# A change to a kernel

A Trainium2 kernel in Tile. Each change is traced through the code before it is run; then its result is given, and at the end why.

## The inputs

From the reference program:

~~~python
kernel_name = 'mk_conv_seq_d4_conv_nchw192_4d2840'
~~~

The reference program's inputs, by name, type and shape:

~~~text
x: float32 [4, 192, 64, 64]
L0_conv_gamma1: float32 [192]
L0_conv_beta1: float32 [192]
L0_conv_gamma2: float32 [192]
L0_conv_beta2: float32 [192]
L0_conv_temperature: float32 [6, 1, 1]
L0_conv_w_qkv: float32 [576, 192]
L0_conv_w_proj: float32 [192, 192]
L0_conv_w_p: float32 [18, 192, 3, 3]
L0_conv_b_p: float32 [18]
L0_conv_w_d: float32 [192, 192, 3, 3]
L0_conv_w_fc1: float32 [192, 768]
L0_conv_b_fc1: float32 [768]
L0_conv_w_fc2: float32 [768, 192]
L0_conv_b_fc2: float32 [192]
L1_conv_g_w: float32 [96, 192]
L1_conv_g_b: float32 [96]
L1_conv_theta_w: float32 [96, 192]
L1_conv_theta_b: float32 [96]
L1_conv_phi_w: float32 [96, 192]
L1_conv_phi_b: float32 [96]
L1_conv_W_w: float32 [192, 96]
L1_conv_W_b: float32 [192]
L2_conv_n1g: float32 [192]
L2_conv_n1b: float32 [192]
L2_conv_qkv_w: float32 [576, 192]
L2_conv_qkv_b: float32 [576]
L2_conv_temp: float32 [6, 1, 1]
L2_conv_rpb: float32 [225, 6]
L2_conv_proj_w: float32 [192, 192]
L2_conv_proj_b: float32 [192]
L2_conv_hft_w: float32 [192, 1, 3, 3]
L2_conv_hft_b: float32 [192]
L2_conv_n2g: float32 [192]
L2_conv_n2b: float32 [192]
L2_conv_fc1_w: float32 [768, 192]
L2_conv_fc1_b: float32 [768]
L2_conv_sgn_g: float32 [384]
L2_conv_sgn_b: float32 [384]
L2_conv_sg_w: float32 [384, 1, 3, 3]
L2_conv_sg_b: float32 [384]
L2_conv_fc2_w: float32 [192, 384]
L2_conv_fc2_b: float32 [192]
L3_conv_w1: float32 [48, 192]
L3_conv_gamma: float32 [48]
L3_conv_beta: float32 [48]
L3_conv_running_mean: float32 [48]
L3_conv_running_var: float32 [48]
L3_conv_w2: float32 [1728, 48]
L3_conv_b2: float32 [1728]
L3_conv_bias: float32 [192]
~~~

## The kernel

This version passes the check below. Parts that the changes do not touch are left out, as marked.

~~~python
from contextlib import ExitStack
import numpy as np
import concourse.bass as bass
import concourse.tile as tile
from concourse import mybir
from concourse.masks import make_identity
from concourse._compat import with_exitstack
F32 = mybir.dt.float32
I32 = mybir.dt.int32
AF = mybir.ActivationFunctionType
ALU = mybir.AluOpType
AX = mybir.AxisListType
PSUM = bass.MemoryType.PSUM
DRAM = bass.MemoryType.DRAM
B, C, H, W = 4, 192, 64, 64
HW = H * W
P = 96
NCH = 8
CN = HW // NCH
HEADS = 6
NEG = -1.0e30
WP = 66
NT = 33
XNW = WP * WP + 4
MID = WP + 1
TROWS = 35 * 128
RING = 11
GATHER_STEPS = NT * 9 + 12
TAPS = [(0, 1), (2, 3), (4, 5), (6, 7), (8,)]
QN, G, EXTRA = 256, 4, 2
NQ, NG = HW // QN, HW // 128 // G
WS, STRIDE, PAD = 8, 6, 3
NWIN = 11
SW = STRIDE * NWIN + 2
WG = 4
# ... lines 36 to 48 left out
def conv_seq_kernel(ctx: ExitStack, tc: tile.TileContext, a, out: bass.AP):
    nc = tc.nc
    big = ctx.enter_context(tc.tile_pool(name="big", bufs=2))
    wpool = ctx.enter_context(tc.tile_pool(name="weights", bufs=1))
    stats = ctx.enter_context(tc.tile_pool(name="stats", bufs=2))
    dram = ctx.enter_context(tc.tile_pool(name="tables", bufs=1, space=DRAM))
# ... lines 55 to 62 left out
    V = {}
    at = 0
    for name, n in _V96:
        V[name] = v96[:, at : at + 2 * n].rearrange("p (k n) -> p k n", k=2)
        at += 2 * n
    for name in _V96_ONE:
        V[name] = v96[:, at : at + 1]
# ... lines 70 to 72 left out
    at = 0
    for name, m, n in _V128:
        V[name] = v128[:, at : at + m * n].rearrange("p (m n) -> p m n", m=m)
# ... lines 76 to 91 left out
    bias = const([128, 3, 2, WS * WS], "bias")
    N1 = 2 * WS - 1
    with tc.tile_pool(name="rpb", bufs=1) as rp:
# ... lines 95 to 107 left out
    ident = const([128, 128], "ident")
# ... lines 109 to 111 left out
    mean384 = const([128, 128], "mean384")
# ... lines 113 to 132 left out
    for c in range(0, 32, HEADS):
        n = min(HEADS, 32 - c)
        nc.sync.dma_start(out=sel6[P : P + HEADS, c : c + n], in_=ident[0:HEADS, 0:n])
    def folded(name, gamma, beta, bias_):
        n = a[name].shape[1]
        to = dram.tile([P, 2, n], F32, tag=f"scaled_{name}", name=f"scaled_{name}")
        b2 = const([128, n // 128], f"bias_{name}")
        with tc.tile_pool(name="fold", bufs=1) as fp, tc.tile_pool(name="foldps", bufs=1, space=PSUM) as pp:
            w = fp.tile([P, 2, n], F32, tag="w", name=f"w_{name}")
            nc.sync.dma_start(out=w, in_=a[name].rearrange("(k p) n -> p k n", p=P))
            p = pp.tile([128, n // 128], F32, tag="p", name=f"p_{name}")
# ... lines 144 to 148 left out
            nc.vector.tensor_tensor(b2, p, bias_.rearrange("p m n -> p (m n)"), ALU.add)
            for k in range(2):
                nc.vector.tensor_scalar_mul(w[:, k, :], w[:, k, :], gamma[:, k])
            nc.sync.dma_start(out=to, in_=w)
        return to, b2
    fc1_dram, fc1_bias = folded("fc1", V["l0_g2"], V["l0_b2"], V["l0_bfc1"])
    fc1b_dram, fc1b_bias = folded("fc1T", V["l2_n2g"], V["l2_n2b"], V["l2_fc1b"])
    with tc.tile_pool(name="foldq", bufs=1, space=PSUM) as pp:
        p = pp.tile([128, 2, 512], F32, tag="p", name="p_qkv")
        n = 3 * C // 2
        for u in range(2):
            for k in range(2):
                nc.tensor.matmul(
                    p[P : P + 1, u, 0:n], lhsT=V["l2_n1b"][:, k], rhs=qkvT[:P, k, bass.ts(u, n)], start=k == 0, stop=k == 1
                )
        row = qkvT[P : P + 1, 1, :].rearrange("p (u n) -> p u n", u=2)
        nc.vector.tensor_tensor(row, row, p[P : P + 1, :, 0:n], ALU.add)
        for k in range(2):
            nc.vector.tensor_scalar_mul(qkvT[:P, k, :], qkvT[:P, k, :], V["l2_n1g"][:, k])
    def diagonals(name, w, m, taps, pool):
        p = w.shape[0]
        t = pool.tile([p, m, len(taps), p], F32, tag=f"diag_{name}", name=f"diag_{name}")
        for k in range(m):
            for j, tap in enumerate(taps):
                nc.gpsimd.tensor_scalar_mul(t[:, k, j, :], ident[:p, :p], w[:, k, tap : tap + 1])
        return t
    outb = const([P, 2], "outb")
    with tc.tile_pool(name="outb", bufs=1, space=PSUM) as pp:
        p = pp.tile([P, 2], F32, tag="outb", name="pob")
        for h in range(2):
            nc.tensor.matmul(p[:, h : h + 1], lhsT=wW[:, bass.ts(h, P)], rhs=V["l1_gb"], start=True, stop=True)
        nc.vector.tensor_tensor(outb, p, V["l1_Wb"].rearrange("p k n -> p (k n)"), ALU.add)
    tables = []
    with tc.tile_pool(name="zero", bufs=1) as zp:
        zero = zp.tile([128, 4 * C], F32, tag="zero", name="zero")
        nc.gpsimd.memset(zero, 0.0)
        for i in range(2):
            t = dram.tile([TROWS, 4 * C], F32, tag=f"table{i}", name=f"table{i}")
            first, last = 2 * WP + 2, WP + 1 + NT * 128
            nc.sync.dma_start(out=t[0:128], in_=zero)
            nc.sync.dma_start(out=t[128:first], in_=zero[: first - 128])
            nc.sync.dma_start(out=t[last : last + 128], in_=zero)
            nc.sync.dma_start(out=t[last + 128 : TROWS], in_=zero[: TROWS - last - 128])
            tables.append(t)
    xn_drams = [dram.tile([P, 2, XNW], F32, tag=f"xnd{i}", name=f"xnd{i}") for i in range(2)]
    x_drams = [dram.tile([P, 2, HW], F32, tag=f"xd{i}", name=f"xd{i}") for i in range(2)]
    def variances(pv, sq, mean):
        m, n = sq.shape[1:]
        for k in range(m):
            for j in range(4):
                nc.tensor.matmul(
                    pv[32 * j : 32 * j + 32, :], lhsT=mean[:, 0:32], rhs=sq[:, k, bass.ts(j, n // 4)],
                    start=k == 0, stop=k == m - 1,
                )
# ... lines 203 to 207 left out
    MEAN, DIFFERENCE, SQUARE, VARIANCE, INVERSE = range(5)
    def layer_norm_steps(src, n, dst, sb, ps, name, affine=None, rows=None, tag="v", bufs=2, own=""):
        pm = ps.tile([128, 512], F32, tag="n", name=f"pm_{name}")[:P, :n]
        for k in range(2):
            nc.tensor.matmul(pm, lhsT=mean192, rhs=src[:, k, :], start=k == 0, stop=k == 1)
        yield MEAN
        d = sb.tile([P, 2, 512], F32, tag=f"ln_d{own}", name=f"d_{name}", bufs=bufs)[:, :, :n]
        dst = d if dst is None else dst
        nc.vector.tensor_tensor(d, src, pm.unsqueeze(1).to_broadcast([P, 2, n]), ALU.subtract)
        yield DIFFERENCE
        sq = sb.tile([P, 2, 512], F32, tag=f"ln_sq{own}", name=f"sq_{name}")[:, :, :n]
        nc.scalar.activation(sq, d, AF.Square)
        yield SQUARE
        pv = ps.tile([128, 512], F32, tag=tag, name=f"pv_{name}", bufs=1)[:, 0 : n // 4]
        variances(pv, sq, mean192)
        r = sb.tile([128, 128], F32, tag="ln_r", name=f"r_{name}", bufs=2)[:, 0 : n // 4]
        nc.scalar.activation(r, pv, AF.Sqrt, bias=eps)
        yield VARIANCE
        nc.vector.reciprocal(r, r)
        yield INVERSE
        pb = spread_quarters(r, n, P, ps, name)
        for k in range(2):
            of, to, r = d[:, k, :], dst[:, k] if rows else dst[:, k, :], pb
            if rows:
                of, r = (t.rearrange("p (r c) -> p r c", r=rows) for t in (of, r))
            if affine is None:
                nc.vector.tensor_tensor(to, of, r, ALU.mult)
            else:
                nc.vector.tensor_tensor(of, of, r, ALU.mult)
                nc.scalar.activation(to, of, AF.Identity, bias=affine[1][:, k], scale=affine[0][:, k])
        return dst
# ... lines 239 to 245 stand in the diff
    def layer_norm(*args, **kw):
# ... lines 247 to 253 stand in the diff
        idx = pool.tile([128, NT, 9], I32, name=f"idx_{b}", tag="idx")
        xn = big.tile([P, 2, XNW], F32, tag="x", name=f"xn_{b}")
        xnv = xn[:, :, 0 : WP * WP].rearrange("p k (r c) -> p k r c", r=WP)
        for k in range(2):
            nc.gpsimd.memset(xn[:, k, 0:MID], 0.0)
            nc.gpsimd.memset(xn[:, k, 65 * WP : XNW], 0.0)
            nc.gpsimd.memset(
                xn[:, k, 2 * WP - 1 : 65 * WP - 1].rearrange("p (r c) -> p r c", c=WP)[:, :, 0:2], 0.0
            )
            nc.gpsimd.memset(xnv[:, k, 64, 65:66], 0.0)
        with ExitStack() as s:
            sb = s.enter_context(tc.tile_pool(name="l0a", bufs=2))
            s1 = s.enter_context(tc.tile_pool(name="l0a1", bufs=1))
            ps = s.enter_context(tc.tile_pool(name="l0aps", bufs=2, space=PSUM))
            for i in range(NCH):
                xi = sb.tile([P, 2, CN], F32, tag="xi", name=f"xi_{b}_{i}")
                nc.sync.dma_start(out=xi, in_=given(b)[:, :, bass.ts(i, CN)])
                layer_norm(
# ... lines 272 to 279 stand in the diff
                nc.sync.dma_start(out=wp[:, k, :, 0:18], in_=a["wp"][P * k : P * k + P])
            bp = s1.tile([128, 1], F32, tag="bp", name=f"bp_{b}")
            nc.gpsimd.memset(bp, 0.0)
            for q in range(4):
                nc.sync.dma_start(out=bp[32 * q : 32 * q + 18, :], in_=a["bp"])
# ... lines 285 to 328 stand in the diff
            nc.vector.tensor_copy(fi, pos)
            nc.vector.tensor_copy(fl, fi)
            nc.vector.tensor_tensor(fr, fl, pos, ALU.is_gt)
            nc.vector.tensor_tensor(fl, fl, fr, ALU.subtract)
            nc.vector.tensor_tensor(fr, pos, fl, ALU.subtract)
            nc.vector.tensor_scalar(pos, fr, -1.0, 1.0, ALU.mult, ALU.add)
            nc.vector.scalar_tensor_tensor(
                fl[:, :, 0:9], fl[:, :, 0:9], float(WP), fl[:, :, 9:18], ALU.mult, ALU.add
            )
            nc.vector.tensor_scalar(idx, fl[:, :, 0:9], float(MID), None, ALU.add)
        return pos, fr, idx
    def gather(b, s, at, m2):
        table = tables[b % len(tables)]
        pos, fr, idx = at
        keep = s.enter_context(tc.tile_pool(name="l0k", bufs=1))
        wkT, wvT, wv, wprojT = (halves(n, keep) for n in ("wkT", "wvT", "wv", "wprojT"))
        def long(name):
            n = a[name].shape[1]
            lo, hi = (keep.tile([128, n], F32, tag=f"{name}_{i}", name=f"{name}_{i}_{b}") for i in range(2))
            nc.sync.dma_start(out=lo, in_=a[name][64:C])
            nc.sync.dma_start(out=hi[64:128], in_=a[name][0:64])
            return lo, hi
        wk_long, wv_long = long("wkT"), long("wvT")
# ... lines 352 to 356 left out
        sb = s.enter_context(tc.tile_pool(name="l0b", bufs=3))
        ps = s.enter_context(tc.tile_pool(name="l0bps", bufs=1, space=PSUM))
# ... lines 359 to 361 left out
        for taps in TAPS:
            acc = [ps.tile([128, 512], F32, tag=f"h{h}", name=f"h{h}_{b}_{taps[0]}") for h in range(2)]
            for t in range(NT):
                e = t * 128 + MID
                xo = sb.tile([128, 2, C], F32, tag="xo", name=f"xo_{b}_{t}_{taps[0]}")
                if len(taps) == 2:
                    tt = sb.tile([128, C], F32, tag="tt", name=f"ti_{b}_{t}_{taps[0]}")
                else:
                    tt = xo[:, 1, :]
                nc.sync.dma_start(out=tt, in_=table[e : e + 128, 3 * C : 4 * C])
                for j, tap in enumerate(taps):
                    gt = ring[:, count % RING]
                    count += 1
                    nc.gpsimd.indirect_dma_start(
                        out=gt.rearrange("p r q c -> p (r q c)"), out_offset=None, in_=table[:, :],
                        in_offset=bass.IndirectOffsetOnAxis(ap=idx[:, t, tap : tap + 1], axis=0),
                    )
                    row = sb.tile([128, 2, C], F32, tag="row", name=f"row_{b}_{t}_{tap}")
                    nc.scalar.activation(row, gt[:, :, 0, :], AF.Copy, scale=pos[:, t, 9 + tap : 10 + tap])
                    nc.vector.scalar_tensor_tensor(
                        row, gt[:, :, 1, :], fr[:, t, 9 + tap : 10 + tap], row, ALU.mult, ALU.add
                    )
                    nc.scalar.activation(xo[:, j, :], row[:, 0, :], AF.Copy, scale=pos[:, t, tap : tap + 1])
                    nc.vector.scalar_tensor_tensor(
                        xo[:, j, :], row[:, 1, :], fr[:, t, tap : tap + 1], xo[:, j, :], ALU.mult, ALU.add
                    )
                    if j + 1 < len(taps):
                        yield
                for m in range(3):
                    nc.tensor.matmul(
                        acc[m // 2][:, bass.ts(m % 2, C)], lhsT=xo.rearrange("p j c -> p (j c)")[:, bass.ts(m, 128)],
                        rhs=tt, start=t == 0 and m % 2 == 0, stop=t == NT - 1, skip_group_check=True,
                    )
                yield
            m = 3 * (taps[0] // 2)
            nc.scalar.copy(hs[:, m : m + 2, :], acc[0][:, 0 : 2 * C].rearrange("p (j c) -> p j c", c=C))
            nc.scalar.copy(hs[:, m + 2, :], acc[1][:, 0:C])
        att = keep.tile([P, 2, P], F32, name=f"att_{b}", tag="att")
        sb = s.enter_context(tc.tile_pool(name="l0c", bufs=1))
        pg = ps.tile([128, 512], F32, tag="h0", name=f"pg_{b}")[:P, 0 : 2 * C].rearrange("p (k o) -> p k o", k=2)
        for c in range(2):
            for m in range(14):
                rows = slice(0, 128 if m < 13 else 64)
                nc.tensor.matmul(
                    pg[:, c, :], lhsT=hs[rows, m, bass.ts(c, P)], rhs=wd[rows, m, :], start=m == 0 and c == 0,
                    stop=m == 13, skip_group_check=True,
                )
            yield
        ts = sb.tile([P, 2, C], F32, tag="ts", name=f"ts_{b}")
        nc.vector.tensor_copy(ts, pg)
        yield
# ... lines 413 to 419 left out
        sq = hs[:P, 0:4, :].rearrange("p (k m) c -> p k m c", k=2)
        for c in range(2):
            pu = ps.tile([128, 512], F32, tag=f"h{c}", name=f"pu_{b}_{c}")[:P, 0 : 2 * C].rearrange("p (m c) -> p m c", m=2)
            for m, (w, split) in enumerate(((wkT, wk_long), (wvT, wv_long))):
# ... lines 424 to 426 left out
                nc.vector.tensor_tensor(sq[:, c, m, :], pu[:, m, :], w[:, c, :], ALU.mult)
            yield
        pn = ps.tile([128, 512], F32, tag="h0", name=f"pn_{b}")[:P, 0:C]
        pv = ps.tile([128, 512], F32, tag="h1", name=f"pv_{b}")[:P, 0:2]
        for c in range(2):
            nc.tensor.matmul(pn, lhsT=ones[:P, :P], rhs=sq[:, c, 0, :], start=c == 0, stop=c == 1)
        for h in range(2):
            for c in range(2):
                nc.tensor.matmul(
                    pv[:, h : h + 1], lhsT=sq[:, c, 1, bass.ts(h, P)], rhs=ones[:P, 0:1], start=c == 0, stop=c == 1
# ... lines 437 to 439 left out
        yield
        for r, p in ((rv, pv), (rk, pn)):
# ... lines 442 to 474 left out
    def mlp0(b, m2, pool, sb, ps):
        fc1, fc2 = halves_of("fc1", fc1_dram, pool), thick("fc2", 6, pool)
        xs, xns, norms = {}, {}, {}
# ... lines 478 to 480 left out
        def load_normalized(i):
            xn = xns[i] = pool.tile([P, 2, 8, WP], F32, tag="xn", name=f"xb_{b}_{i}")
            r = (1 + 8 * i) * WP
            nc.sync.dma_start(out=xn.rearrange("p k r c -> p k (r c)"), in_=xn_drams[b % 2][:, :, r : r + 8 * WP])
        def attend(i):
            x, xn = xs[i], xns.pop(i)
# ... lines 487 to 497 left out
        def norm(i, upto=None):
# ... lines 499 to 555 left out
    def layer1(b, kv, beside):
        ph, gx = kv
        with ExitStack() as s:
            keep = s.enter_context(tc.tile_pool(name="l1", bufs=1))
            sb = s.enter_context(tc.tile_pool(name="l1a", bufs=2))
            ps = s.enter_context(tc.tile_pool(name="l1ps", bufs=2, space=PSUM))
            ps1 = s.enter_context(tc.tile_pool(name="l1ps1", bufs=1, space=PSUM))
            step = 0
            if beside is not None:
                beside = beside(s)
# ... lines 566 to 584 left out
            def score(i, g):
# ... lines 586 to 588 left out
                to = slot(i, g)
# ... lines 590 to 595 left out
            def negated_max(i):
# ... lines 597 to 599 left out
                pt = ps1.tile([128, 2, 128], F32, tag="a", name=f"mt_{b}_{i}")
# ... lines 601 to 659 left out
    def windows(b, oi, load_image):
        inside = slice(PAD, PAD + W)
        with ExitStack() as s:
            sb = s.enter_context(tc.tile_pool(name="l2a", bufs=2))
            s1 = s.enter_context(tc.tile_pool(name="l2a1", bufs=1))
            ps = s.enter_context(tc.tile_pool(name="l2aps", bufs=1, space=PSUM))
            ps2 = s.enter_context(tc.tile_pool(name="l2aps2", bufs=2, space=PSUM))
# ... lines 667 to 679 left out
            given, norms, xws, qws = {}, {}, {}, {}
# ... lines 681 to 684 left out
            def load(wr):
                r0, r1, at = new_rows(wr)
# ... lines 687 to 696 left out
            def shared(wr, i):
                to, of = sets[wr % 2][i], sets[1 - wr % 2][i]
# ... lines 699 to 733 left out
            def scores(wr, g):
                qw, ks = qws[wr], sets[wr % 2][2]
                p = ps.tile([128, 3, 512], F32, tag="s", name=f"s_{b}_{wr}_{g}")
                for w in range(WG):
                    of = min(WG * g + w, NWIN - 1)
                    for h in range(2):
                        for e in range(3):
                            rows = slice(32 * e, 32 * e + 32)
                            at = 128 * (w // 2) + 64 * h
# ... lines 743 to 758 left out
            def exponentials(wr, g, ex):
                nc.scalar.activation(ex, ex, AF.Exp)
                ex = ex.rearrange("p (e u) j -> p e u j", e=3)
                sums = sb.tile([128, WG // 2, HEADS], F32, tag="sums", name=f"es_{b}_{wr}_{g}")
# ... lines 763 to 768 left out
            def turned(wr, g, pair, given):
# ... lines 770 to 772 left out
                pv = ps2.tile([128, 512], F32, tag="a", name=f"v_{b}_{wr}_{g}_{pair}")
# ... lines 774 to 782 left out
                pt = ps2.tile([128, 512], F32, tag="a", name=f"t_{b}_{wr}_{g}_{pair}")
# ... lines 784 to 788 left out
            def outputs(wr, pair, wins, v, et, sums):
                if wins[0] == 0:
                    pos[wr] = ps.tile([128, 2, WS, W], F32, tag="o", name=f"o_{b}_{wr}")
                for i, w in enumerate(wins):
                    c0 = STRIDE * w - PAD
                    d0, d1 = max(0, -c0), min(WS, W - c0)
                    first, last = w == 0, w == NWIN - 1
                    to = pos[wr][:, :, :, c0 + d0 : c0 + d1]
# ... lines 797 to 804 left out
                    nc.tensor.matmul(
                        to[P : P + HEADS, 0], lhsT=sums[:, pair, :], rhs=pixels, start=first, stop=last,
                        skip_group_check=True,
                    )
            def collect(wr):
                top = STRIDE * wr - PAD
                po = pos.pop(wr)
                ot = ots[wr] = sb.tile([P + HEADS, 2, WS, W], F32, tag="ot", name=f"ot_{b}_{wr}")
                nc.scalar.copy(ot[:, 0], po[0 : P + HEADS, 0])
                nc.scalar.copy(ot[:P, 1], po[:P, 1])
                if wr > 0:
                    prev = ots.pop(wr - 1)
                    for of in ((slice(0, P + HEADS), 0), (slice(0, P), 1)):
                        to = ot[of + (slice(0, WS - STRIDE),)]
                        nc.gpsimd.tensor_add(to, to, prev[of + (slice(STRIDE, WS),)])
            def ended(wr):
                top = STRIDE * wr - PAD
                last = top + STRIDE if wr < NWIN - 1 else H
                d0, d1 = max(0, -top), last - top
                return d0, d1, (d1 - d0) * W, (top + d0) * W
            def inverses(wr):
                d0, d1, n, _ = ended(wr)
                q = n // 4
                of = ots[wr][P : P + HEADS, 0, d0:d1, :].rearrange("p r c -> p (r c)")
# ... lines 829 to 835 left out
            def finish(wr, h):
                d0, d1, n, at = ended(wr)
# ... lines 838 to 845 left out
            pos, ots, inv = {}, {}, {}
# ... lines 847 to 902 left out
    def strips(held):
        tiles = {}
        def get(i):
            if i not in tiles:
                t = tiles[i] = held[:, i % held.shape[1]]
                nc.gpsimd.memset(t[:, :, :, 0:1], 0.0)
                nc.gpsimd.memset(t[:, :, :, W + 1 : W + 2], 0.0)
                if i == 0:
                    nc.gpsimd.memset(t[:, :, 0, 1 : W + 1], 0.0)
                if i == NCH - 1:
                    nc.gpsimd.memset(t[:, :, 9, 1 : W + 1], 0.0)
            return tiles[i]
        def share(i):
            if i > 0:
                nc.gpsimd.tensor_copy(get(i - 1)[:, :, 9, 1 : W + 1], get(i)[:, :, 1, 1 : W + 1])
                nc.gpsimd.tensor_copy(get(i)[:, :, 0, 1 : W + 1], get(i - 1)[:, :, 8, 1 : W + 1])
        return get, share
    def depthwise(strip, w, k, diag, taps, acc, ps, name):
        parts = strip.shape[0]
        def src(tap):
            return strip[:, k, tap // 3 : tap // 3 + 8, tap % 3 : tap % 3 + W]
        to = acc.rearrange("p (r c) -> p r c", c=W)
        last = None
        if taps:
            p = ps.tile([128, CN], F32, tag="t", name=name)[:parts]
            for j, tap in enumerate(taps):
                nc.tensor.matmul(p, lhsT=diag[:, k, j, :], rhs=src(tap), start=j == 0, stop=j == len(taps) - 1)
            last = p.rearrange("p (r c) -> p r c", c=W)
        for tap in range(9):
            if tap in taps:
                continue
            if last is None:
                nc.vector.tensor_scalar_mul(to, src(tap), w[:, k, tap : tap + 1])
            else:
                nc.vector.scalar_tensor_tensor(to, src(tap), w[:, k, tap : tap + 1], last, ALU.mult, ALU.add)
            last = to
    def project(b, x, oi, ps, taps):
        with ExitStack() as s:
            sb = s.enter_context(tc.tile_pool(name="l2b", bufs=2))
            s1 = s.enter_context(tc.tile_pool(name="l2b1", bufs=1))
            projT = halves("projT", s1)
            hft_diag = diagonals("hft", V["l2_hftw"], 2, taps, s1) if taps else None
            get, share = strips(s1.tile([P, 3, 2, 10, W + 2], F32, tag="hft", name=f"hft_{b}"))
            prs = {}
            def first(i):
                pr = sb.tile([P, 2, CN], F32, tag="pr", name=f"pr_{b}_{i}", bufs=3)
                prs[i] = pr
                for h in range(2):
                    p = ps.tile([128, CN], F32, tag="h", name=f"pp_{b}_{i}_{h}")[:P]
                    for k in range(2):
                        nc.tensor.matmul(
                            p, lhsT=projT[:, k, bass.ts(h, P)], rhs=oi[:, k, bass.ts(i, CN)], start=k == 0, stop=k == 1
                        )
                    nc.scalar.activation(pr[:, h, :], p, AF.Identity, bias=V["l2_projb"][:, h])
                sums = [pr.rearrange("p k n -> p (k n)").rearrange("p (r c) -> p r c", c=W)]
                for lev in range(3):
                    src = sums[-1]
                    nr, ncol = src.shape[1], src.shape[2]
                    pairs = src.rearrange("p (r e) c -> p e r c", e=2)
                    t = sb.tile([P, nr // 2, ncol], F32, tag=f"pt{lev}", name=f"pt_{b}_{i}_{lev}")
                    nc.vector.tensor_tensor(t, pairs[:, 0], pairs[:, 1], ALU.add)
                    pairs = t.rearrange("p r (c e) -> p e r c", e=2)
                    q = sb.tile([P, nr // 2, ncol // 2], F32, tag=f"pq{lev}", name=f"pq_{b}_{i}_{lev}")
                    nc.vector.tensor_tensor(q, pairs[:, 0], pairs[:, 1], ALU.add)
                    sums.append(q)
                for lev in range(1, 4):
                    nc.vector.tensor_scalar_mul(sums[lev], sums[lev], 0.25**lev)
                for lev in (2, 1):
                    fine = sums[lev].rearrange("p (r e) (c f) -> p e r c f", e=2, f=2)
                    coarse = sums[lev + 1]
                    for e in range(2):
                        nc.vector.tensor_tensor(
                            fine[:, e], fine[:, e], coarse.unsqueeze(3).to_broadcast(list(coarse.shape) + [2]), ALU.add
                        )
                t = get(i)
                for k in range(2):
                    nc.scalar.activation(
                        t[:, k, 1:9, 1 : W + 1], pr[:, k, :].rearrange("p (r c) -> p r c", c=W), AF.Copy, scale=3.0
                    )
                    for e in range(2):
                        to = t[:, k, 1 + e : 9 : 2, 1 : W + 1].rearrange("p r (c f) -> p r c f", f=2)
                        mean = sums[1][:, 4 * k : 4 * k + 4, :]
                        nc.vector.tensor_tensor(to, to, mean.unsqueeze(3).to_broadcast([P, 4, 32, 2]), ALU.subtract)
                share(i)
            def second(i):
                acc = sb.tile([P, 2, CN], F32, tag="acc", name=f"ha_{b}_{i}")
                for k in range(2):
                    depthwise(get(i), V["l2_hftw"], k, hft_diag, taps, acc[:, k, :], ps, f"ht_{b}_{i}_{k}")
                    nc.scalar.activation(acc[:, k, :], acc[:, k, :], AF.Sigmoid, bias=V["l2_hftb"][:, k])
                cols = bass.ts(i, CN)
                nc.vector.tensor_tensor(acc, acc, prs.pop(i), ALU.mult)
                nc.vector.tensor_tensor(x[:, :, cols], x[:, :, cols], acc, ALU.add)
            for i in range(NCH):
                first(i)
                yield 0.5
                if i > 0:
                    second(i - 1)
                    yield 1.0
            second(NCH - 1)
            yield 1.0
    def mlp(b, x, sums, sb, ps, taps):
        with ExitStack() as s:
            s1 = s.enter_context(tc.tile_pool(name="l2c1", bufs=1))
            fc1b, fc2b = halves_of("fc1T", fc1b_dram, s1), thick("fc2T", 3, s1)
# ... lines 1007 to 1013 stand in the diff
                if ms[0] == 3:
                    z1s[i] = s1.tile([128, 3, CN], F32, tag="z1", name=f"z1_{b}_{i}", bufs=3)
                    z2s[i] = s1.tile([128, 3, CN], F32, tag="z2", name=f"z2_{b}_{i}", bufs=2)
                for m in ms:
                    p = ps.tile([128, CN], F32, tag="h", name=f"h2_{b}_{i}_{m}")
                    for k in range(2):
                        nc.tensor.matmul(
                            p, lhsT=fc1b[:, k, bass.ts(m, 128)], rhs=hns[i][:, k, :], start=k == 0, stop=k == 1
                        )
                    nc.scalar.activation(
                        (z1s if m < 3 else z2s)[i][:, m % 3, :], p, AF.Gelu, bias=fc1b_bias[:, m : m + 1]
                    )
            def gate_mean(i):
                p = ps.tile([128, CN], F32, tag="n", name=f"zm_{b}_{i}")
                for m in range(3):
                    nc.tensor.matmul(p, lhsT=mean384, rhs=z2s[i][:, m, :], start=m == 0, stop=m == 2)
# ... lines 1030 to 1040 stand in the diff
                z2 = z2s.pop(i)
                pb = spread_quarters(r.pop(i), CN, 128, ps, f"z_{b}_{i}")
                nc.vector.tensor_tensor(z2, z2, pb.unsqueeze(1).to_broadcast([128, 3, CN]), ALU.mult)
                t = get(i)
                for m in range(3):
                    nc.scalar.activation(
                        t[:, m, 1:9, 1 : W + 1], z2[:, m, :].rearrange("p (r c) -> p r c", c=W), AF.Identity,
                        bias=V["l2_sgnb"][:, m], scale=V["l2_sgng"][:, m],
                    )
                share(i)
            def taps_of(i, m):
                acc = s1.tile([128, CN], F32, tag="acc", name=f"ga_{b}_{i}_{m}", bufs=2)
                depthwise(get(i), V["l2_sgw"], m, gate_diag, taps, acc, ps, f"gt_{b}_{i}_{m}")
                z1 = z1s[i][:, m, :]
                nc.vector.scalar_tensor_tensor(z1, acc, V["l2_sgb"][:, m], z1, ALU.add, ALU.mult)
            def narrow(i):
                z1 = z1s.pop(i)
                for h in range(2):
                    p = ps.tile([128, CN], F32, tag="h", name=f"f2_{b}_{i}_{h}")[:P]
                    for m in range(3):
                        nc.tensor.matmul(p, lhsT=fc2b[:, m, bass.ts(h, P)], rhs=z1[:, m, :], start=m == 0, stop=m == 2)
                    ends.append((i, h, p))
            def end():
                while ends:
                    i, h, p = ends.pop(0)
                    to = x[:, h, bass.ts(i, CN)]
                    nc.vector.scalar_tensor_tensor(
                        to, p, V["l2_fc2b"][:, h], to, ALU.add, ALU.add, accum_out=sums[:, h, i : i + 1]
                    )
            begin(0)
            hns[0] = links(norms.pop(0))
            with tc.manual_schedule():
                for i in range(NCH + 2):
                    gating, norming, last = i < NCH, i + 1 < NCH, i - 2
                    if last >= 0:
                        taps_of(last, 0)
                    end()
                    if gating:
                        widen(i, (3, 4, 5))
                    if norming:
                        begin(i + 1)
                        links(norms[i + 1], MEAN)
# ... lines 1083 to 1115 stand in the diff
            w1T = halves("w1T", s1)
            w2T = s1.tile([48, 4, C], F32, tag="w2T", name=f"w2T_{b}")
            nc.sync.dma_start(out=w2T, in_=a["w2T"][:, 0:4, :])
            mean = s1.tile([P, 2], F32, name=f"mean_{b}", tag="mean")
            nc.vector.tensor_reduce(mean, sums, AX.X, ALU.add)
            nc.vector.tensor_scalar_mul(mean, mean, 1.0 / HW)
            p = ps.tile([128, CN], F32, tag="h", name=f"pt_{b}")[:48, 0:1]
            for k in range(2):
                nc.tensor.matmul(p, lhsT=w1T[:, k, :], rhs=mean[:, k : k + 1], start=k == 0, stop=k == 1)
            gamma, beta, rmean, rvar = (v48[:, i : i + 1] for i in range(4))
            t = s1.tile([48, 2], F32, name=f"t_{b}", tag="t")
            nc.scalar.activation(t[:, 1:2], rvar, AF.Sqrt, bias=eps[:48])
            nc.vector.reciprocal(t[:, 1:2], t[:, 1:2])
            nc.vector.tensor_tensor(t[:, 0:1], p, rmean, ALU.subtract)
            nc.vector.tensor_scalar(t[:, 0:1], t[:, 0:1], gamma, t[:, 1:2], ALU.mult, ALU.mult)
            nc.vector.tensor_scalar(t[:, 0:1], t[:, 0:1], beta, 0.0, ALU.add, ALU.max)
            pw = ps.tile([128, CN], F32, tag="h", name=f"pw3_{b}")[:P, 0:8].rearrange("p (h t) -> p h t", h=2)
            for h in range(2):
                for tap in range(4):
                    nc.tensor.matmul(
                        pw[:, h, tap : tap + 1], lhsT=w2T[:, tap, bass.ts(h, P)], rhs=t[:, 0:1], start=True, stop=True
                    )
            w = s1.tile([P, 2, 4], F32, name=f"w3_{b}", tag="w")
# ... lines 1139 to 1156 stand in the diff
                        (2, ov[:, k, a0:, 0 : W - 1], up[:, :, 1:W]),
# ... lines 1158 to 1164 stand in the diff
            sb = s.enter_context(tc.tile_pool(name="norms", bufs=1))
            ps = s.enter_context(tc.tile_pool(name="restps", bufs=2, space=PSUM))
            wide = s.enter_context(tc.tile_pool(name="restps2", bufs=3 if alone else 5, space=PSUM))
            psums = Psums({"n": ps, "v": ps, "t": ps, "h": wide})
            other = iter(())
            if not alone:
                other = mlp0(b + 1, m2, s.enter_context(tc.tile_pool(name="l0d", bufs=1)), sb, psums)
            credit = 0.0
# ... lines 1173 to 1179 stand in the diff
                    next(other, None)
                    credit -= 1.0
            for _ in other:
                pass
    def weave(b, at, m2):
        def begin(s):
            parts = gather(b, s, at, m2)
            done = 0
            def go(step):
                nonlocal done
                upto = GATHER_STEPS + 1 if step is None else GATHER_STEPS * step // (NQ * NG)
                while done < upto:
                    done += 1
                    next(parts, None)
            return go
        return begin
    class Psums:
        def __init__(self, pools):
# ... lines 1198 to 1211 stand in the diff
        wide = s.enter_context(tc.tile_pool(name="l0dps2", bufs=5, space=PSUM))
        for _ in mlp0(0, m2, pool, sb, Psums({"n": ps, "v": ps, "h": wide})):
            pass
    for b in range(B):
        with ExitStack() as s:
            sb = s.enter_context(tc.tile_pool(name="l1x", bufs=1))
            ph = sb.tile([P, HW], F32, name=f"ph_{b}", tag="ph")
            gx = sb.tile([128, HW // 128, P + 1], F32, name=f"gx_{b}", tag="gx")
            beside, m2 = None, None
            if b + 1 < B:
                m2 = stats.tile([P, 2, C], F32, tag="m2", name=f"m2_{b + 1}")
            with ExitStack() as s2:
                making = keys(
                    b, ph, gx, s2.enter_context(tc.tile_pool(name="l1k", bufs=2)),
# ... lines 1226 to 1232 stand in the diff
                beside = weave(b + 1, at, m2)
            layer1(b, (ph, gx), beside)
        begun.close()
        sums = stats.tile([P, 2, NCH], F32, tag="sums", name=f"sums_{b}")
        x = big.tile([P, 2, HW], F32, tag="x", name=f"x_{b}")
        def load_image():
            for q in range(NCH):
                nc.sync.dma_start(out=x[:, :, bass.ts(q, CN)], in_=x_drams[b % 2][:, :, bass.ts(q, CN)])
        oi = big.tile([P, 2, HW], F32, tag="x", name=f"oi_{b}")
        windows(b, oi, load_image)
        held = [oi]
        del oi
        rest(b, x, held, sums, m2)
        del x
def _halves(v):
    v = v.reshape(2, P, -1)
    return np.concatenate([v[0], v[1]], axis=1)
def _arrays(i):
    T = lambda v: np.ascontiguousarray(v.T)
    vec = {
        "l0_g1": i["L0_conv_gamma1"], "l0_b1": i["L0_conv_beta1"], "l0_g2": i["L0_conv_gamma2"],
        "l0_b2": i["L0_conv_beta2"], "l0_bfc2": i["L0_conv_b_fc2"],
        "l0_temp": np.repeat(i["L0_conv_temperature"].reshape(HEADS), 32),
        "l1_Wb": i["L1_conv_W_b"], "l1_gb": i["L1_conv_g_b"], "l1_thetab": i["L1_conv_theta_b"],
# ... lines 1257 to 1261 left out
        "l3_bias": i["L3_conv_bias"], "l3_b2": i["L3_conv_b2"].reshape(C, 9),
# ... lines 1263 to 1267 left out
    p = np.arange(NT * 128).reshape(NT, 128).T
    tap = np.arange(9)
    p0 = np.concatenate(
        [(p // WP + 1)[:, :, None] + tap // 3 - 1, (p % WP + 1)[:, :, None] + tap % 3 - 1], axis=2
    ).astype(np.float32)
    qkv = i["L0_conv_w_qkv"]
    return {
# ... lines 1275 to 1277 left out
        "p0": p0,
        "wp": i["L0_conv_w_p"].reshape(18, C, 9).transpose(1, 2, 0),
        "bp": i["L0_conv_b_p"].reshape(18, 1),
        "wd": i["L0_conv_w_d"].reshape(C, C, 9).transpose(1, 2, 0),
        "wkT": T(qkv[C : 2 * C]), "wvT": T(qkv[2 * C :]), "wv": qkv[2 * C :],
        "wprojT": T(i["L0_conv_w_proj"]), "fc1": i["L0_conv_w_fc1"], "fc2": i["L0_conv_w_fc2"],
        "thetaT": T(i["L1_conv_theta_w"]), "phiT": T(i["L1_conv_phi_w"]), "gT": T(i["L1_conv_g_w"]),
        "wW": T(i["L1_conv_W_w"]),
        "qkvT": T(i["L2_conv_qkv_w"]), "qkvb": i["L2_conv_qkv_b"].reshape(1, 3 * C),
        "projT": T(i["L2_conv_proj_w"]), "fc1T": T(i["L2_conv_fc1_w"]), "fc2T": T(i["L2_conv_fc2_w"]),
        "rpb": T(i["L2_conv_rpb"][::-1]),
        "w1T": T(i["L3_conv_w1"]), "w2T": i["L3_conv_w2"].reshape(C, 9, 48).transpose(2, 1, 0),
# ... lines 1290 to 1293 left out
def kernel(**inputs):
    import concourse.bacc as bacc
    from concourse.bass_utils import run_bass_kernel_spmd
# ... lines 1297 to 1303 left out
    out = nc.dram_tensor("out_0_dram", (B, C, H, W), F32, kind="ExternalOutput").ap()
# ... lines 1305 to 1308 left out
~~~

## The check

Each version is built for the chip and then run in the instruction-level simulator with its race detector on. The run must end, and the outputs must be finite and agree with the reference within bounds. A version can fail by a data race, a semaphore race, a deadlock, NaN or inf, wrong values, a read of memory that it has not written, or a refusal by the build. The simulator fills memory that was never written with NaN and refuses most reads of bytes that still belong to an earlier tile. Tile gives a tile its slot at its first write; tiles of one tag take their slots in the order in which the code first writes them, while other ready work may be reordered; a deadlock over slots is found when the kernel is built. The race detector takes semaphore waits and drains, with what follows from them, as order. Queue order serves between TensorE's matmuls and transposes, except in the row-tile case below; on another engine it does not order a compute instruction's write after an earlier compute instruction's read, whatever the distance. It also counts as data races, when nothing orders them, two engines on one PSUM bank and 32-partition quadrant, reads included; two matmuls from different row tiles of one tiling mode into one bank and quadrant; and two Pool instructions in which different Q7 cores both read or both write the same 16 partitions, the cores being counted from each operand's start partition. A wait on an engine's compute instruction covers its earlier compute instructions. Most reads of SBUF or PSUM bytes last written under another tensor's name are refused, padding included.

## Change 1, to the kernel above

~~~diff
--- before.py
+++ after.py
@@ -239,7 +239,8 @@
     def links(steps, upto=None):
         while True:
             try:
-                if next(steps) == upto:
+                link = next(steps)
+                if upto is not None and link == upto:
                     return None
             except StopIteration as end:
                 return end.value
@@ -247,7 +248,7 @@
         return links(layer_norm_steps(*args, **kw))
     def given(b):
         return a["x"][b].rearrange("(k p) h w -> p k (h w)", p=P)
-    def offsets(b, pool, beside=None):
+    def offsets(b, pool, table_last=False):
         table = tables[b % len(tables)]
         pos = pool.tile([128, NT, 18], F32, name=f"pos_{b}", tag="pos")
         fr = pool.tile([128, NT, 18], F32, name=f"fr_{b}", tag="fr")
@@ -272,8 +273,7 @@
                     xi, CN, xnv[:, :, 1 + 8 * i : 9 + 8 * i, 1:65], sb, ps, f"l0_{b}_{i}",
                     affine=(V["l0_g1"], V["l0_b1"]), rows=8,
                 )
-                if beside is not None:
-                    beside()
+                yield
             wp = s1.tile([P, 2, 9, 32], F32, tag="wp", name=f"wp_{b}")
             nc.gpsimd.memset(wp, 0.0)
             for k in range(2):
@@ -285,44 +285,50 @@
             p0 = s1.tile([128, NT, 18], F32, tag="p0", name=f"p0_{b}")
             nc.sync.dma_start(out=p0, in_=a["p0"])
             G, T = 11, 3
-            for g in range(NT // G):
-                tt = sb.tile([128, G, C], F32, tag="tt", name=f"tt_{b}_{g}")
-                for j in range(G):
-                    t0 = (g * G + j) * 128 + MID
-                    pt = ps.tile([128, C], F32, tag="tr", name=f"pt_{b}_{g}_{j}")
-                    for k in range(2):
-                        nc.tensor.transpose(pt[:, bass.ts(k, P)], xn[:, k, t0 : t0 + 128], ident[:P, :P])
-                    nc.scalar.copy(tt[:, j, :], pt)
-                for q in range(4):
-                    e = g * G * 128 + (2 - q // 2) * WP + 2 - q % 2
-                    nc.sync.dma_start(
-                        out=table[e : e + G * 128, bass.ts(q, C)].rearrange("(j p) c -> p j c", p=128), in_=tt
-                    )
-            nc.sync.dma_start(out=xn_drams[b % 2], in_=xn)
-            for g0 in range(0, NT // T, 4):
-                ng = min(4, NT // T - g0)
-                m = 32 * ng
-                po = ps.tile([128, T * 128], F32, tag="off", name=f"po_{b}_{g0}", bufs=1)
-                for tap in range(9):
-                    for k in range(2):
-                        for q in range(ng):
-                            o = (g0 + q) * T * 128 + (tap // 3) * WP + tap % 3
-                            nc.tensor.matmul(
-                                po[32 * q : 32 * q + 32], lhsT=wp[:, k, tap, :], rhs=xn[:, k, o : o + T * 128],
-                                start=tap == 0 and k == 0, stop=tap == 8 and k == 1,
-                            )
-                ot = sb.tile([128, T * 128], F32, tag="ot", name=f"ot_{b}_{g0}")
-                nc.scalar.activation(ot[:m], po[:m], AF.Identity, bias=bp[:m])
-                pp = ps.tile([128, T, 4, 32], F32, tag="tr", name=f"pp_{b}_{g0}")
-                for j in range(T):
-                    nc.tensor.transpose(
-                        pp[:, j, 0:ng, :].rearrange("p q o -> p (q o)"), ot[:m, bass.ts(j, 128)], ident[:m, :m]
-                    )
-                tiles = slice(g0 * T, (g0 + ng) * T)
-                nc.vector.tensor_tensor(
-                    pos[:, tiles, :].rearrange("p (q j) o -> p j q o", j=T), pp[:, :, 0:ng, 0:18],
-                    p0[:, tiles, :].rearrange("p (q j) o -> p j q o", j=T), ALU.add,
-                )
+            def write_table():
+                for g in range(NT // G):
+                    tt = sb.tile([128, G, C], F32, tag="tt", name=f"tt_{b}_{g}")
+                    for j in range(G):
+                        t0 = (g * G + j) * 128 + MID
+                        pt = ps.tile([128, C], F32, tag="tr", name=f"pt_{b}_{g}_{j}")
+                        for k in range(2):
+                            nc.tensor.transpose(pt[:, bass.ts(k, P)], xn[:, k, t0 : t0 + 128], ident[:P, :P])
+                        nc.scalar.copy(tt[:, j, :], pt)
+                    for q in range(4):
+                        e = g * G * 128 + (2 - q // 2) * WP + 2 - q % 2
+                        nc.sync.dma_start(
+                            out=table[e : e + G * 128, bass.ts(q, C)].rearrange("(j p) c -> p j c", p=128), in_=tt
+                        )
+                    yield
+                nc.sync.dma_start(out=xn_drams[b % 2], in_=xn)
+            def convolve():
+                for g0 in range(0, NT // T, 4):
+                    ng = min(4, NT // T - g0)
+                    m = 32 * ng
+                    po = ps.tile([128, T * 128], F32, tag="off", name=f"po_{b}_{g0}", bufs=1)
+                    for tap in range(9):
+                        for k in range(2):
+                            for q in range(ng):
+                                o = (g0 + q) * T * 128 + (tap // 3) * WP + tap % 3
+                                nc.tensor.matmul(
+                                    po[32 * q : 32 * q + 32], lhsT=wp[:, k, tap, :], rhs=xn[:, k, o : o + T * 128],
+                                    start=tap == 0 and k == 0, stop=tap == 8 and k == 1,
+                                )
+                    ot = sb.tile([128, T * 128], F32, tag="ot", name=f"ot_{b}_{g0}")
+                    nc.scalar.activation(ot[:m], po[:m], AF.Identity, bias=bp[:m])
+                    pp = ps.tile([128, T, 4, 32], F32, tag="tr", name=f"pp_{b}_{g0}")
+                    for j in range(T):
+                        nc.tensor.transpose(
+                            pp[:, j, 0:ng, :].rearrange("p q o -> p (q o)"), ot[:m, bass.ts(j, 128)], ident[:m, :m]
+                        )
+                    tiles = slice(g0 * T, (g0 + ng) * T)
+                    nc.vector.tensor_tensor(
+                        pos[:, tiles, :].rearrange("p (q j) o -> p j q o", j=T), pp[:, :, 0:ng, 0:18],
+                        p0[:, tiles, :].rearrange("p (q j) o -> p j q o", j=T), ALU.add,
+                    )
+                    yield
+            for part in (convolve(), write_table()) if table_last else (write_table(), convolve()):
+                yield from part
             nc.vector.tensor_scalar(pos, pos, -1.0, 65.0, ALU.max, ALU.min)
             fi = s1.tile([128, NT, 18], I32, name=f"fi_{b}", tag="fi")
             fl = s1.tile([128, NT, 18], F32, name=f"fl_{b}", tag="fl")
@@ -1007,7 +1013,7 @@
             gate_diag = diagonals("gate", V["l2_sgw"], 3, taps, s1) if taps else None
             get, share = strips(big.tile([128, 4, 3, 10, W + 2], F32, tag="x", name=f"gate_{b}"))
             z1s, z2s, norms, hns, ends = {}, {}, {}, {}, []
-            r = {}
+            r, sqs = {}, {}
             def begin(i):
                 norms[i] = layer_norm_steps(x[:, :, bass.ts(i, CN)], CN, None, sb, ps, f"l2n2_{b}_{i}")
             def widen(i, ms):
@@ -1030,11 +1036,12 @@
                 return p
             def gate_difference(i, p):
                 nc.vector.tensor_tensor(z2s[i], z2s[i], p.unsqueeze(1).to_broadcast([128, 3, CN]), ALU.subtract)
+            def gate_square(i):
+                sq = sqs[i] = s1.tile([128, 3, CN], F32, tag="zsq", name=f"zsq_{b}_{i}")
+                nc.scalar.activation(sq, z2s[i], AF.Square)
             def gate_variance(i):
-                sq = s1.tile([128, 3, CN], F32, tag="zsq", name=f"zsq_{b}_{i}")
-                nc.scalar.activation(sq, z2s[i], AF.Square)
                 pv = ps.tile([128, 512], F32, tag="v", name=f"pvz_{b}_{i}", bufs=1)[:, 0:128]
-                variances(pv, sq, mean384)
+                variances(pv, sqs.pop(i), mean384)
                 r[i] = s1.tile([128, 128], F32, tag="zr", name=f"rz_{b}_{i}")
                 nc.scalar.activation(r[i], pv, AF.Sqrt, bias=eps)
             def gate_scale(i):
@@ -1083,33 +1090,34 @@
                     if gating:
                         p = gate_mean(i)
                     if norming:
-                        links(norms[i + 1], DIFFERENCE)
+                        links(norms[i + 1], SQUARE)
                     if gating:
                         gate_difference(i, p)
+                        gate_square(i)
                         widen(i, (0, 1, 2))
                     if last >= 0:
                         taps_of(last, 1)
-                    yield 1.0
                     if norming:
                         links(norms[i + 1], VARIANCE)
                     if gating:
                         gate_variance(i)
-                    if last >= 0:
-                        taps_of(last, 2)
-                    yield 1.0
                     if norming:
                         links(norms[i + 1], INVERSE)
                     if gating:
                         nc.vector.reciprocal(r[i], r[i])
+                    if last >= 0:
+                        taps_of(last, 2)
+                    yield 1.0 if gating else 1.5
                     if norming:
                         hns[i + 1] = links(norms.pop(i + 1))
                     if gating:
                         gate_scale(i)
                     hns.pop(i, None)
+                    yield 1.0 if last < 0 else 0.5 if gating else 1.5
                     if last >= 0:
                         narrow(last)
                 end()
-    def layer3(b, x, sums, ps):
+    def layer3(b, x, sums, ps, alone):
         with ExitStack() as s:
             sb = s.enter_context(tc.tile_pool(name="l3", bufs=2))
             s1 = s.enter_context(tc.tile_pool(name="l31", bufs=1))
@@ -1139,18 +1147,40 @@
             nc.vector.tensor_tensor(w, pw, V["l3_b2"][:, :, 0:4], ALU.add)
             xv = x.rearrange("p k (r c) -> p k r c", c=W)
             dst = out[b].rearrange("(k p) h w -> p k (h w)", p=P)
-            R = 16
+            diag = None
+            if alone:
+                diag = s1.tile([P, 2, 4, P], F32, tag="diag3", name=f"diag3_{b}")
+                for k in range(2):
+                    for tap in range(4):
+                        eng = nc.vector if tap % 2 else nc.gpsimd
+                        eng.tensor_scalar_mul(diag[:, k, tap, :], ident[:P, :P], w[:, k, tap : tap + 1])
+            R = 8
             for i in range(H // R):
-                o = sb.tile([P, 2, R * W], F32, tag="o", name=f"out_{b}_{i}")
+                o = sb.tile([P, 2, R * W], F32, tag="o", name=f"out_{b}_{i}", bufs=3)
                 ov = o.rearrange("p k (r c) -> p k r c", c=W)
                 a0 = 1 if i == 0 else 0
                 for k in range(2):
                     src = xv[:, k, R * i : R * i + R]
                     up = xv[:, k, R * i - 1 + a0 : R * i + R - 1]
-                    nc.vector.tensor_scalar(
-                        ov[:, k, :, 1:W], src[:, :, 0 : W - 1], w[:, k, 3:4], V["l3_bias"][:, k], ALU.mult, ALU.add
-                    )
-                    nc.vector.tensor_copy(ov[:, k, :, 0:1], V["l3_bias"][:, k].unsqueeze(1).to_broadcast([P, R, 1]))
+                    if alone and (2 * i + k) % 5 in (1, 3):
+                        p = ps.tile([128, CN], F32, tag="h", name=f"po3_{b}_{i}_{k}")[:P]
+                        pv = p.rearrange("p (r c) -> p r c", c=W)
+                        terms = [
+                            (1, pv[:, a0:], up),
+                            (0, pv[:, a0:, 1:W], up[:, :, 0 : W - 1]),
+                            (2, pv[:, a0:, 0 : W - 1], up[:, :, 1:W]),
+                            (3, pv[:, :, 1:W], src[:, :, 0 : W - 1]),
+                        ]
+                        for j, (tap, to, of) in enumerate(terms):
+                            nc.tensor.matmul(
+                                to, lhsT=diag[:, k, tap, :], rhs=of, start=j == 0, stop=j == 3, skip_group_check=True
+                            )
+                        nc.scalar.activation(o[:, k, :], p, AF.Identity, bias=V["l3_bias"][:, k])
+                        continue
+                    nc.scalar.activation(
+                        ov[:, k, :, 1:W], src[:, :, 0 : W - 1], AF.Identity, bias=V["l3_bias"][:, k], scale=w[:, k, 3:4]
+                    )
+                    nc.gpsimd.tensor_copy(ov[:, k, :, 0:1], V["l3_bias"][:, k].unsqueeze(1).to_broadcast([P, R, 1]))
                     for tap, to, of in (
                         (1, ov[:, k, a0:, :], up),
                         (0, ov[:, k, a0:, 1:W], up[:, :, 0 : W - 1]),
@@ -1158,7 +1188,7 @@
                     ):
                         nc.vector.scalar_tensor_tensor(to, of, w[:, k, tap : tap + 1], to, ALU.mult, ALU.add)
                 nc.sync.dma_start(out=dst[:, :, bass.ts(i, R * W)], in_=o)
-                yield 1.0
+                yield 0.5
     def rest(b, x, oi, sums, m2):
         with ExitStack() as s:
             alone = m2 is None
@@ -1173,7 +1203,7 @@
             def main():
                 yield from project(b, x, oi.pop(), psums, HFT_PE if alone else ())
                 yield from mlp(b, x, sums, sb, psums, GATE_PE if alone else ())
-                yield from layer3(b, x, sums, psums)
+                yield from layer3(b, x, sums, psums, alone)
             for part in main():
                 credit += part
                 while credit >= 1.0:
@@ -1198,14 +1228,19 @@
             self.pools = pools
         def tile(self, *args, tag, **kw):
             return self.pools[tag].tile(*args, tag=tag, **kw)
-    begun = ExitStack()
+    begun, at = ExitStack(), None
     second = begun.enter_context(tc.tile_pool(name="l0second", bufs=1))
     with ExitStack() as s:
         sb = s.enter_context(tc.tile_pool(name="l0first", bufs=1))
         m2 = stats.tile([P, 2, C], F32, tag="m2", name="m2_0")
-        for _ in gather(0, s, offsets(0, sb), m2):
-            pass
-        at = offsets(1, second)
+        parts = offsets(1, second, table_last=True)
+        for k, _ in enumerate(gather(0, s, links(offsets(0, sb)), m2)):
+            if k % 20 == 10 and k < 15 * 20:
+                try:
+                    next(parts)
+                except StopIteration as end:
+                    at = end.value
+        assert at is not None
     with ExitStack() as s:
         sb, pool = (s.enter_context(tc.tile_pool(name=n, bufs=1)) for n in ("norms0", "l0d0"))
         ps = s.enter_context(tc.tile_pool(name="l0dps", bufs=2, space=PSUM))
@@ -1226,7 +1261,11 @@
                     s2.enter_context(tc.tile_pool(name="l1kps", bufs=2, space=PSUM)),
                 )
                 if 0 < b < B - 1:
-                    at = offsets(b + 1, sb, lambda: next(making, None))
+                    parts = offsets(b + 1, sb)
+                    for _ in range(NCH):
+                        next(parts)
+                        next(making, None)
+                    at = links(parts)
                 for _ in making:
                     pass
             if b + 1 < B:
~~~

### Trace

1. Hunks in order.
 - `links`: the stop test gains `upto is not None`.
 - `offsets`: `beside` goes, `table_last` comes, and a bare `yield` follows each of the 8 layer norms. It becomes a generator.
 - Table and convolution loops become `write_table` and `convolve` (tags `tt`, `tr`, `off`, `ot`), run in either order.
 - `mlp`: `gate_square` is split from `gate_variance` (tag `zsq`, dict `sqs`); stops and yields move.
 - `layer3`: `alone`, `diag3`, R 16 to 8, tag `o` with three buffers, a TensorE branch on PSUM tag `h`, ScalarE and Pool in place of two VectorE operations, yield 0.5.
 - `rest` passes `alone`.
 - Start-up: `offsets(1)` is stepped inside `gather(0)`.
 - Middle batches: `offsets(b + 1)` is stepped against `making`.

2. `links`. `offsets` yields None, and the old test `next(steps) == upto` with `upto` None would have stopped at its first yield. The new test runs on to `return end.value`. MEAN is 0, which is not None, so `links(norms[i + 1], MEAN)` still stops at 0. `links(norms.pop(i + 1))` still runs to the end and returns `dst`. This hunk is consistent.

3. Are there enough steps for `offsets(1)` to finish? Its yields are 8 for the layer norms, 3 for `convolve` (g0 = 0, 4, 8) and 3 for `write_table` (33 // 11), so 14. The 15th `next` raises StopIteration carrying `pos, fr, idx`. The condition `k % 20 == 10 and k < 15 * 20` is met at k = 10, 30, ..., 290, which is 15 times. `gather` yields 33 * 9 = 297 times in its tap loops alone, so k = 290 exists. `at` is set and the assertion holds.

4. Do the interleaved generators touch the same memory? `gather(0)` reads `tables[0]`; `offsets(1)` writes `tables[1]` and `xn_drams[1]`. The argument `links(offsets(0, sb))` completes before `gather` begins, so the first write of `xn_1` comes after `xn_0` in tag `x`, and the tag has two slots. `write_table` and `convolve` both only read `xn`; their outputs are disjoint (`table` against `pos`), so `table_last` may swap them. No clash here.

5. Pool nesting at start-up. `gather` opens `l0k`, `l0b`, `l0bps` before its first yield. `offsets(1)` opens `l0a`, `l0a1`, `l0aps` at k = 10 and closes them at k = 290. `gather` opens `l0c` only after its 297 tap yields. Opening and closing therefore nest.

6. PSUM at start-up. `l0aps` visibly holds `n` twice, `v` once, `tr` twice, `off` once: 6 banks. `gather` shows `h0` and `h1`, one each: 2 banks, total 8. Could the omitted `spread_quarters` add a tag? In the passing code `offsets` ran inside the lifetime of `l1kps` with two buffers, so anything beyond 6 would already have left less than one such tag its room. The sum stands at 8 of 8, with the omitted lines of `gather` unseen. The SBUF total cannot be formed because many constants are left out.

7. Middle batches. For b = 1 and 2, eight rounds of `next(parts)` then `next(making, None)` give the former order: norm 0, step, norm 1, step, up to norm 7, step. `links(parts)` then runs the table and the convolution with `table_last` False, as before, and hands back the tuple.

8. `mlp`. In trip i the order is `gate_mean(i)`, `links(..., SQUARE)`, `gate_difference(i, p)`, `gate_square(i)`, `widen`, `taps_of(last, 1)`, VARIANCE, `gate_variance(i)`. Could `zsq` be overwritten early? `sqs.pop(i)` is consumed by `variances` in the same trip with no yield in between, so trip i+1 writes the slot after its readers are issued. `ln_sq` likewise lives from SQUARE to VARIANCE without a yield. `ln_r` and `zr` are held over the first yield, as they were over the second yield before. At i = 0 `last` is -2, so no taps; at i = 9 neither gating nor norming is true, and only `taps_of(7, ...)` and `narrow(7)` run. Every name is written before use.

9. `layer3`, legality. `diag` is built from `ident` and `w` in SBUF on Pool and VectorE. `gpsimd.tensor_copy` moves SBUF to SBUF. The matmuls contract 96 partitions into a 512-column tile, one bank, and ScalarE reads that PSUM. Three `o` buffers of 4096 B replace two of 8192 B, and `diag3` adds 4096 B, so the named tiles balance. When `alone` is False `diag` stays None and the branch is skipped.

10. `layer3`, coverage of the PSUM tile. Which (i, k) take the branch? `(2 * i + k) % 5 in (1, 3)`: i = 0, k = 1 gives 1, so it is taken in the very first strip. A middle one: i = 4, k = 0 gives 8 % 5 = 3, taken, with `a0` = 0; there `(1, pv[:, a0:], up)` covers rows 0..7 and all 64 columns, so the tile is full. The last, i = 7, gives 14 % 5 = 4 and 15 % 5 = 0, not taken.

11. The trip i = 0, k = 1 by hand, with `a0 = 1 if i == 0`. `up` is rows 0..6.
 - Tap 1 with `start=True` writes `pv` rows 1..7, all columns.
 - Tap 0 writes rows 1..7, columns 1..63.
 - Tap 2 writes rows 1..7, columns 0..62.
 - Tap 3 writes `pv[:, :, 1:W]`: rows 0..7, columns 1..63.

 Row 0, columns 1..63 come only from tap 3 with `start=False`. The Trainium skill's PSUM page states that a `first_mm` matmul clears the written bits of the whole 2 KiB bank over its quadrants, so these elements are overwritten and are right. Row 0, column 0 is named by none of the four outputs.

12. Does anything else fill that element? The VectorE/ScalarE path sets it through `gpsimd.tensor_copy(ov[:, k, :, 0:1], ...)`, but the branch ends in `continue` before that line. The same PSUM page says that `first_mm` clears bits and not data, so the element keeps its old bytes. Then `nc.scalar.activation(o[:, k, :], p, AF.Identity, ...)` reads all 512 columns of `p`, element 0 included, on 96 partitions.

13. Whose bytes are they? Tag `h` sits in `wide` with three buffers when alone. `f2_...`, `h2_...` and `pp_...` tiles have filled those slots at full width, so the slot carries an earlier tile's data under another name. Such a read is refused.

14. Weighing. The branch is reached for b = 3, where `m2` is None and `alone` is True, on every schedule, and the unwritten element is independent of timing. Start-up PSUM at 8 banks rests partly on unseen lines and shows no fault. The build should go through, the first three batches should run, and the last batch's first `layer3` strip should stop at ScalarE's read of `po3_3_0_1` with a read of another tile's data.

Verdict before the run: it reads memory that it has not written, or goes out of bounds (chance of passing: 4 in 100).

### Result

The version read memory that it had not written, or went out of bounds.

~~~text
RuntimeError: Attempt to read data for psum tensor po3_3_0_1_52092 (id: 3481) accessed memory that's potentially conflicting with
  - f2_3_7_1_52036 (line 1230, id: 3478)
~~~

## Trying a fix

Steps 11 to 13 found this fault: `po3_3_0_1` is the tile of b = 3, i = 0, k = 1, and `f2_3_7_1` is the earlier `h` tile whose bytes remain at row 0, column 0. Every TensorE strip needs a full-width first matmul, which any i above 0 has.

~~~diff
--- before.py
+++ after.py
@@ -1163,5 +1163,5 @@
                     src = xv[:, k, R * i : R * i + R]
                     up = xv[:, k, R * i - 1 + a0 : R * i + R - 1]
-                    if alone and (2 * i + k) % 5 in (1, 3):
+                    if alone and (2 * i + k) % 5 in (2, 4):
                         p = ps.tile([128, CN], F32, tag="h", name=f"po3_{b}_{i}_{k}")[:P]
                         pv = p.rearrange("p (r c) -> p r c", c=W)
~~~

The residues 2 and 4 select 2, 4, 7, 9, 12 and 14 of `2 * i + k`, again six strips, with i from 1 to 7. There `a0` is 0, so tap 1 with `start=True` writes all 512 columns before ScalarE reads them. The i = 0 strips get column 0 from Pool. No tile or space is added. What remains is a race or wrong value later in the last batch that the stop hid; the printed lines show none. Chance of passing: 90 in 100.

The patched version passed the check.

The run confirms that the check's refusal is gone; it was not run on a chip. The patch cures the fault: all six TensorE strips have i above 0. TensorE still takes six of the sixteen `(i, k)` pairs, but none of them is a pair that it took before: the new residues move all six, not only `i = 0, k = 1`. The try's "needs a full-width first matmul" is too strong: the outputs of the four matmuls need only name every element together, and taps 1 and 3 already gave the rest of `pv` at i = 0. The other hunks were not tested alone.

## Why change 1 failed

The deciding rule, that most reads of bytes that still belong to an earlier tile are refused, is the check's. Before the change, the `tensor_scalar` over columns 1 to 63 and the `tensor_copy` of column 0 wrote every element of each strip before its DMA. The PSUM page adds that `first_mm` clears bits, not data, so a chip would put a stale value plus bias, instead of the bias alone, into that pixel (chip not run): harm.

The trace in hindsight. The forecast was right, and by the right cause: steps 10 to 13 decided it by running i = 0, k = 1 and finding row 0, column 0 unwritten.

Step 8 is false in "only `taps_of(7, ...)` and `narrow(7)` run": at i = 9 `end()` also runs, draining what `narrow(6)` left. Step 9 is false in "`diag3` adds 4096 B, so the named tiles balance": 2 * 4 * 96 * 4 is 3072 B, while `o` falls from 16384 to 12288 B, so the total shrinks by 1024 B.

Step 6's PSUM sum and the unformed SBUF total rested on left-out lines. The build and the patched version's pass settle that both fit.

To carry over. When an elementwise path is replaced by accumulating matmuls into a PSUM tile, check on the border strip that the outputs together name every element the evacuation reads, since `first_mm` clears bits and leaves the data.
